# A change to a kernel

A Trainium2 kernel in raw Bass. Each change is traced through the code before it is run; then its result is given, and at the end why.

## The inputs

From the reference program:

~~~python
kernel_name = 'mk_adaln_ffn_d1_seqx_r4_dd4f9b'
_drawn_inputs = setup_inputs
def setup_inputs(seed: int=0):
    np.random.seed(seed)
    _w = jnp.asarray
    def _rec_inputs():
        import jax
        import jax.numpy as jnp
        _rk = jax.random.key(seed)
        x = -0.000125 + 0.9999 * jax.random.normal(jax.random.fold_in(_rk, 1), (8, 256, 1024), jnp.float32)
        _lenS = 256 - jax.random.randint(jax.random.fold_in(_rk, 7), (8,), 0, max(1, 256 // 4) + 1, jnp.int32)
        _lenS2 = 256 - jax.random.randint(jax.random.fold_in(_rk, 8), (8,), 0, max(1, 256 // 4) + 1, jnp.int32)
        itok_B_3_7 = jax.random.randint(jax.random.fold_in(_rk, 11), (8,), 3, 8, jnp.int32)
        return (x, itok_B_3_7)
    x, itok_B_3_7 = _rec_inputs()
    def _L0_cond_setup():
        import jax, jax.numpy as jnp
        import numpy as np
        MAX_LORAS, OUT, IN = (8, 1024, 1024)
        B, S = (4, 512)
        key = jax.random.key(seed)
        k1, k2, k3 = jax.random.split(key, 3)
        x = jax.random.normal(k1, (B, S, IN), dtype=jnp.float32)
        weight = jax.random.normal(k2, (MAX_LORAS, OUT, IN), dtype=jnp.float32) * 0.02
        adapter_ids = jax.random.randint(k3, (B,), 0, MAX_LORAS, dtype=jnp.int32)
        return {'x': x, 'weight': weight, 'adapter_ids': adapter_ids}
    _L0_cond_all = _L0_cond_setup()
    _L0_cond_in = {k: v for k, v in _L0_cond_all.items() if k in ('weight',)}
    del _L0_cond_all
    def _L0_ffn_setup():
        import jax, jax.numpy as jnp
        import numpy as np
        D_IN = 1024
        D_OUT = 1024
        RANK = 16
        NUM_EXPERTS = 8
        TOP_K = 2
        SCALING = 32.0 / RANK
        key = jax.random.key(seed)
        ks = jax.random.split(key, 6)
        x = jax.random.normal(ks[0], (4, 512, D_IN), dtype=jnp.float32)
        W_base = jax.random.normal(ks[1], (D_OUT, D_IN), dtype=jnp.float32) * (1.0 / np.sqrt(D_IN))
        b_base = jax.random.normal(ks[2], (D_OUT,), dtype=jnp.float32) * 0.01
        W_router = jax.random.normal(ks[3], (NUM_EXPERTS, D_IN), dtype=jnp.float32) * 0.01
        A_stack = jax.random.uniform(ks[4], (NUM_EXPERTS, RANK, D_IN), dtype=jnp.float32, minval=-1.0, maxval=1.0) * (1.0 / np.sqrt(D_IN))
        B_stack = jax.random.normal(ks[5], (NUM_EXPERTS, D_OUT, RANK), dtype=jnp.float32) * 0.02
        return {'x': x, 'W_base': W_base, 'b_base': b_base, 'W_router': W_router, 'A_stack': A_stack, 'B_stack': B_stack}
    _L0_ffn_all = _L0_ffn_setup()
    _L0_ffn_in = {k: v for k, v in _L0_ffn_all.items() if k in ('W_base', 'b_base', 'W_router', 'A_stack', 'B_stack')}
    del _L0_ffn_all
    return {'x': x, 'itok_B_3_7': itok_B_3_7, 'L0_cond_weight': _L0_cond_in['weight'], 'L0_ffn_W_base': _L0_ffn_in['W_base'], 'L0_ffn_b_base': _L0_ffn_in['b_base'], 'L0_ffn_W_router': _L0_ffn_in['W_router'], 'L0_ffn_A_stack': _L0_ffn_in['A_stack'], 'L0_ffn_B_stack': _L0_ffn_in['B_stack']}
def setup_inputs(seed=0):
    import zlib
    import numpy as np
    out = dict(_drawn_inputs(seed))
    spreads = {}
    factors = {'L0_ffn_b_base': 6.611}
    for name, (base, spread) in spreads.items():
        noise = np.random.default_rng([zlib.crc32(name.encode()), seed]).standard_normal(out[name].shape)
        drawn = base * np.exp(spread * noise) if base else spread * noise
        out[name] = jnp.asarray(drawn.astype(out[name].dtype))
    for name, factor in factors.items():
        out[name] = (out[name] * factor).astype(out[name].dtype)
    return out
~~~

## The kernel

This version passes the check below. Parts that the changes do not touch are left out, as marked.

~~~python
from contextlib import ExitStack
import concourse.bass as bass
import numpy as np
from concourse import mybir
from concourse.alu_op_type import AluOpType as ALU
F32 = mybir.dt.float32
F32R = mybir.dt.float32r
ACT = mybir.ActivationFunctionType
AX = mybir.AxisListType
P = 128
SEQS, TOK, D = 8, 256, 1024
KT = D // P
HT = KT // 2
EXPERTS, RANK = 8, 16
SCALING = 32.0 / RANK
PAIRS = SEQS // 2
PTOK = 2 * TOK
NQ = PTOK // P
GROUPS = 2
GSEQS = SEQS // GROUPS
SLOT = D
RAW = 6
WSLOTS = 4
OUTS = 12
HI, LO = 0, 1
CG = 4
NR = P // CG
C_ALL = EXPERTS * EXPERTS
P1, P2, P5, P6, P7, P4, P3 = range(7)
PRODUCTS = 7
R0, R1, R2 = 0, 2, 4
S_FROM = {P1: R0, P2: R1, P5: R1, P6: R1, P7: R0, P4: R2, P3: R1}
QUARTERS = [("A11", R0, (0, 0)), ("A12", R1, (0, 1)), ("A21", R2, (1, 0)), ("A22", R1, (1, 1)),
            ("A22b", R2, (1, 1)), ("A12b", R0, (0, 1))]
STARTS = 4
START = [("x", 0, 0), ("x", 0, 1), ("w", 0, 0), ("w", 0, 1), ("w", 0, 2), ("w", 0, 3)]
X0, X1, W0, W1 = range(STARTS)
ACT_MOVES = [(X0, 0, 4), (X1, 0, 4)]
SP_MOVES = [(W0, 0, 4), (W0, 4, 8), (W1, 0, 4), (W1, 4, 8)]
HI_PIECES = [(X0, 0, 2), (X0, 2, 4), (X1, 0, 2), (X1, 2, 4), (W0, 0, 2), (W0, 2, 4), (W0, 4, 8), (W1, 0, 4),
             (W1, 4, 8)]
LO_PIECES = [(X0, 0, 2), (X0, 2, 4), (X1, 0, 2), (X1, 2, 4), (W0, 0, 4), (W0, 4, 8), (W1, 0, 4), (W1, 4, 8)]
START_STEPS = [(0, 0, 8), (1, 0, 4), (1, 4, 8)]
WARM, WARM_N = 26, 2 * P
INNER = [(P1, "t1"), ("Y", "Y"), (P6, "t2"), (P5, "C22"), (P7, "t3"), (P3, "C12"), (P4, "C21")]
INNER_TILES = [(j, m) for j, _ in INNER for m in range(HT if j == "Y" else HT // 2)]
INNER_W = {P1: (0, 0), P2: (0, 1), P4: (1, 1)}
INNER_X = {P1: (0, 0), P2: (1, 0), P3: (1, 1)}
U_SUMS, V_SUMS = (P5, P6, P7, P3), (P5, P6, P7, P4)
U_PLACE = (P1, P2, P6, P5, P7, P3, P4)
def inner(g, j, m):
    return g * len(INNER_TILES) + INNER_TILES.index((j, m)) + 1
RESIDENT = {(0, 5): [("a", 0, 0)], (2, 5): [("b", 0, 0)]}
def step_ring(s, t):
    last = s % GSEQS == GSEQS - 1
# ... lines 56 to 76 left out
def slot_of(s, t):
    return (t + 2 * (s // GSEQS)) % WSLOTS
def pair_of(g, j):
    return (2 * j + 2 * g) % WSLOTS
def base_splits(g):
    def s(j):
        return [("S", g, (j, 0)), ("S", g, (j, 1))]
    def t(j):
        return [("T", g, (j, 0)), ("T", g, (j, 1))]
    n = GSEQS * (g + 1)
    last = g == GROUPS - 1
    return {"window": s(P2) + t(P2), P1: t(P5), P2: s(P5) + t(P6), P5: s(P6) + t(P7), P6: s(P7) + t(P4),
            P7: s(P4),
            P4: [("U", g, P1), ("U", g, P2)] + ([] if last else [("x", n, 0), ("x", n, 1)]) +
                [("V", g, P6), ("U", g, P6), ("V", g, P5), ("U", g, P5), ("V", g, P7)],
            P3: [("U", g, P7), ("U", g, P3), ("U", g, P4), ("V", g, P4)] +
                ([] if last else [("w", n, 0), ("w", n, 1), ("w", n, 2), ("w", n, 3)])}
def split_order():
    order = START[STARTS:]
    for g in range(GROUPS):
        for s in range(GSEQS * g, GSEQS * (g + 1)):
            for t in range(KT):
                order += step_splits(s, t)
        stages = base_splits(g)
        for stage in ("window", P1, P2, P5, P6, P7, P4, P3):
            order += stages[stage]
    return order
SPLIT = {key: n + 1 for n, key in enumerate(split_order())}
def sum_order():
    order = [("bd", 0, 0)]
    for g in range(GROUPS):
        for kind, j in (("T", P5), ("S", P5), ("T", P6), ("S", P6), ("T", P7), ("S", P7), ("T", P4), ("S", P3)):
            order += [(kind, g, (j, 0)), (kind, g, (j, 1))]
        order += [("V", g, P5), ("V", g, P6), ("U", g, P5), ("U", g, P6), ("V", g, P7), ("V", g, P4), ("U", g, P7),
                  ("U", g, P3)]
    return order
SUM = {key: n + 1 for n, key in enumerate(sum_order())}
def load_order():
# ... lines 115 to 124 left out
        for key in ring:
# ... lines 126 to 129 left out
LOADS = load_order()
LANDED = {}
for _n, (_key, _slot) in enumerate(LOADS):
    LANDED[_key] = (_slot, 16 * sum(q == _slot for _, q in LOADS[:_n + 1]))
def piece_count(pieces, i, k):
    return next(n + 1 for n, (j, a, b) in enumerate(pieces) if j == i and a <= k < b)
def tile_steps(i):
    return KT if START[i][0] == "w" else HT
FIRSTS = [(c, m) for c in ("t1", "t2", "t3", "C21") for m in range(HT)]
PASSES = [(c, m) for c in ("C11", "C22") for m in range(HT)]
def firsted(g, c, m):
    return g * len(FIRSTS) + FIRSTS.index((c, m)) + 1
def passed(g, c, m):
    return g * len(PASSES) + PASSES.index((c, m)) + 1
def with_residual(g, c, m):
    return 16 * (2 * g + (2 if c == "C21" else 1) if OUT_SLOT[c] + m < HT else g + 1)
def made(g, j, m):
    return g * (PRODUCTS - 1) * HT + j * HT + m + 1
OUT_SLOT = {"t1": 0, "C11": 0, "t2": 4, "C12": 4, "t3": 8, "C22": 8, "C21": 0}
OUT_HALF = {"t1": (0, 0), "C11": (0, 0), "t2": (0, 1), "C12": (0, 1), "t3": (1, 1), "C22": (1, 1), "C21": (1, 0)}
def build(nc, x, ids, w_cond, w_base, w_router, lora_a, lora_b, bias, consts, out):
    with ExitStack() as ctx:
        def sb(name, shape, dt=F32):
            return ctx.enter_context(nc.sbuf_tensor(name, shape, dt))
        def psum(name):
            return ctx.enter_context(nc.psum_tensor(name, [P, 512], F32))
        def sem(name):
            return ctx.enter_context(nc.semaphore(name))
        raw = sb("raw", [P, RAW, SLOT])
        x_hl = sb("x_hl", [P, 2, KT, 2, TOK], F32R)
        wc_hl = sb("wc_hl", [P, WSLOTS, 2, KT, P], F32R)
        xp = sb("xp", [P, 2, KT, PTOK])
        xc_hl = sb("xc_hl", [P, KT, 2, PTOK], F32R)
        a_hl = sb("a_hl", [P, 2, KT, P], F32R)
        b_hl = sb("b_hl", [P, 2, KT + HT, P], F32R)
        out_sb = sb("out_sb", [P, OUTS, PTOK])
# ... lines 166 to 185 left out
        before = const_sb[:].rearrange("p (e j) -> p e j", e=EXPERTS)
        bank_x = [psum(f"bank_x{m}") for m in range(HT)]
        bank_y = [psum(f"bank_y{m}") for m in range(HT)]
# ... lines 189 to 193 left out
        raw_in = [sem(f"raw_in{i}") for i in range(RAW)]
# ... lines 195 to 199 left out
        lo_done = sem("lo_done")
        summed = sem("summed")
# ... lines 202 to 216 left out
        product_done = sem("product_done")
        first_done = sem("first_done")
        pass_done = sem("pass_done")
        res_in = [sem(f"res_in{i}") for i in range(OUTS)]
        stored = [sem(f"stored{i}") for i in range(OUTS)]
        inner_done = sem("inner_done")
        inner_pass = sem("inner_pass")
        end_stored = [sem(f"end_stored{n}") for n in range(6)]
        block = ctx.enter_context(nc.Block())
        GATE_STEPS = 14
# ... lines 227 to 233 left out
        def t_plain(j):
            if j == P2:
                return xp[:, 0, HT:KT]
            return xp[:, 1, 0:HT] if j == P7 else xp[:, 0, 0:HT]
        def half(v, h):
            n = v.shape[1] // 2
            return v[:, h * n:(h + 1) * n]
        def w_quarter(r, c):
            return raw[:, R1 + r].rearrange("p (m k n) -> p m k n", m=2, k=HT)[:, :, 2 * c:2 * c + 2]
        def x_quarter(r, c):
            return xp[:, 1, HT + 2 * r:HT + 2 * r + 2, c * TOK:(c + 1) * TOK]
        def u_plain(j):
            if j in INNER_W:
                return w_quarter(*INNER_W[j])
            return xp[:, 0, HT:KT].rearrange("p k n -> p (k n)") \
                .rearrange("p (q m k n) -> p q m k n", q=4, m=2, k=2)[:, U_SUMS.index(j)]
        def v_plain(j):
            return xp[:, 1, 0:HT].rearrange("p k n -> p (k n)") \
                .rearrange("p (q k n) -> p q k n", q=4, k=2)[:, V_SUMS.index(j)]
        def u_split(g, j, hl):
            q = U_PLACE.index(j)
            if q < 4:
                v = wc_hl[:, pair_of(g, P3) + q // 2, hl, q % 2 * HT:(q % 2 + 1) * HT]
            else:
                v = xc_hl[:, 0:HT].rearrange("p k h n -> p (k h n)") \
                    .rearrange("p (q h i n) -> p q h i n", q=4, h=2, i=HT)[:, q - 4, hl]
            return v.rearrange("p (m k) n -> p m k n", m=2)
        def v_split(j, hl):
            if j in INNER_X:
                r, c = INNER_X[j]
                return xc_hl[:, HT + 2 * r:HT + 2 * r + 2, hl, c * TOK:(c + 1) * TOK]
            return x_hl[:, 1].rearrange("p k h n -> p (k h n)") \
                .rearrange("p (q h k n) -> p q h k n", q=4, h=2, k=2)[:, V_SUMS.index(j), hl]
        def split_dst(key, hl):
            kind, i, j = key
            if kind in ("U", "V"):
                return u_split(i, j, hl) if kind == "U" else v_split(j, hl)
            if kind == "w":
                return wc_hl[:, slot_of(i, j), hl]
            if kind == "x":
                return x_hl[:, i % 2, HT * j:HT * (j + 1), hl, :]
            if kind == "S":
                return wc_hl[:, pair_of(i, j[0]) + j[1], hl]
            if kind == "T":
                return half(t_buffer(j[0]), j[1])[:, :, hl]
            if kind == "a":
                return a_hl[:, hl]
            return b_hl[:, hl, 0:KT] if kind == "b" else b_hl[:, hl, KT:]
        def split_src(key):
            kind, i, j = key
            if kind in ("U", "V"):
                return u_plain(j) if kind == "U" else v_plain(j)
            if kind == "T":
                return half(t_plain(j[0]), j[1])
            if kind == "S":
                slot = S_FROM[j[0]] + j[1]
            else:
                slot = LANDED[("b", 0, 0) if kind == "bd" else key][0]
            v = raw[:, slot].rearrange("p (k n) -> p k n", n=TOK if kind == "x" else P)
            return v[:, 0:HT] if kind == "bd" else v
# ... lines 294 to 303 left out
        def _(sp):
# ... lines 305 to 346 left out
            for n, (j, i, m, a, b) in enumerate(ends):
                sp.wait_ge(inner_pass, inner(g, j, i))
                nc.sync.dma_start(out[2 * g + 1, m, :, a:b], out_sb[:, o + m, a:b]).then_inc(end_stored[n], 16)
            for o in range(OUTS):
                in_c12 = OUT_SLOT["C12"] <= o < OUT_SLOT["C12"] + HT
                sp.wait_ge(stored[o], 16 * (2 * GROUPS if o < HT else GROUPS - 1 if in_c12 else GROUPS))
            for s in end_stored:
                sp.wait_ge(s, 16)
        @block.gpsimd
        def _(pool):
            nc.gpsimd.memset(gate_pad[:], 0.0).then_inc(gate_clear, 1)
            pool.wait_ge(cond_done, 3)
            nc.gpsimd.dma_start(wr_sb[:], w_router).then_inc(wr_in, 16)
            nc.gpsimd.dma_start(const_sb[:], consts).then_inc(consts_in, 16)
            nc.gpsimd.dma_start(bias_sb[:], bias).then_inc(bias_in, 16)
            def residual(g, c, m):
                pool.wait_ge(first_done, firsted(g, c, m))
                oh, n = OUT_HALF[c]
                p = 2 * g + n
                src = x[2 * p:2 * p + 2, oh, :, m * TOK:(m + 1) * TOK].rearrange("b p n -> p b n")
                o = OUT_SLOT[c] + m
                nc.gpsimd.dma_start(out_sb[:, o].rearrange("p (b n) -> p b n", b=2), src, accum_op=ALU.add) \
                    .then_inc(res_in[o], 16)
            def store(g, c, m):
                oh, n = OUT_HALF[c]
                o = OUT_SLOT[c] + m
                if c == "C12":
                    pool.wait_ge(inner_pass, inner(g, P3, m) if m < 2 else inner(g, P4, m - 2))
                elif c == "C21":
                    pool.wait_ge(res_in[o], with_residual(g, c, m))
                else:
                    pool.wait_ge(pass_done, passed(g, c, m))
# ... lines 379 to 408 left out
        def _(act):
            def hi(key):
                kind, i, j = key
                if key in SUM:
                    act.wait_ge(summed, SUM[key])
                elif kind == "S":
                    name = {P1: "A11", P2: "A12", P4: "A22b"}[j[0]]
                    slot, landed = LANDED[name, i, j[1]]
                    act.wait_ge(raw_in[slot], landed)
                elif kind == "U":
                    act.wait_ge(summed, SUM["S", i, (P3, 1)])
                elif kind != "T":
                    slot, landed = LANDED[key]
                    act.wait_ge(raw_in[slot], landed)
                if kind == "S" and j[0] >= P5:
                    act.wait_ge(product_done, made(i, j[0] - 2, 2 * j[1] + 1))
                if kind == "T" and j[0] in (P6, P7, P4):
                    act.wait_ge(product_done, made(i, {P6: P1, P7: P2, P4: P5}[j[0]], HT - 1))
                if kind == "U":
                    q = U_PLACE.index(j)
                    act.wait_ge(product_done, made(i, P7, q // 2 * 2 + 1) if q < 4 else made(i, P4, HT - 1))
                if kind == "V":
                    act.wait_ge(product_done, made(i, P7, HT - 1))
                if kind == "x" and i and i % GSEQS == 0:
                    act.wait_ge(product_done, made(i // GSEQS - 1, P6, HT - 1))
                if kind == "x" and i > GSEQS and i % GSEQS == 1:
                    act.wait_ge(product_done, made(i // GSEQS - 1, P7, HT - 1))
                if kind == "w" and i and i % GSEQS == 0 and j < 4:
                    before = i // GSEQS - 1
                    if j < 2:
                        act.wait_ge(product_done, made(before, P4, 2 * j + 1))
                    else:
                        act.wait_ge(inner_done, inner(before, "Y", 1) if j == 2 else inner(before, P5, 1))
                nc.scalar.copy(split_dst(key, HI), split_src(key)).then_inc(hi_done, 1)
            def first_pass(g, c, m):
                o = OUT_SLOT[c] + m
                j = {"t1": P1, "t2": P6, "t3": P7, "C21": P4}[c]
                i = HT * OUT_HALF[c][0] + m
                if c == "C21":
                    act.wait_ge(stored[o], 16 * (2 * g + 1))
                elif g:
                    act.wait_ge(stored[o], 16 * g * (2 if o < HT else 1))
                act.wait_ge(product_done, made(g, j, m))
                nc.scalar.activation(out_sb[:, o], bank_x[m][:], ACT.Identity, bias=bias_sb[:, i:i + 1]) \
                    .then_inc(first_done, 1)
# ... lines 454 to 471 left out
            for g in range(GROUPS):
# ... lines 473 to 495 left out
                def his(keys):
                    for key in keys:
                        hi(key)
                his(stages[P1])
                if g == 0:
                    act.wait_ge(bias_in, 16)
                first_pass(g, "t1", 0)
                first_pass(g, "t1", 1)
# ... lines 504 to 508 left out
                his(stages[P5])
                his(stages[P6][:2])
                first_pass(g, "t2", 0)
                his(stages[P6][2:])
                for m in range(1, HT):
                    first_pass(g, "t2", m)
                his(stages[P7])
                for m in range(HT - 1):
                    first_pass(g, "t3", m)
                his(stages[P4][:1])
                first_pass(g, "t3", HT - 1)
                n = len(stages[P4]) - 5
                his(stages[P4][1:n])
                first_pass(g, "C21", 0)
                his(stages[P4][n:n + 2])
                first_pass(g, "C21", 1)
                his(stages[P4][n + 2:n + 4])
                first_pass(g, "C21", 2)
                his(stages[P4][n + 4:])
                first_pass(g, "C21", 3)
                his(stages[P3])
        @block.vector
        def _(dve):
            nc.vector.memset(h_hl[:, HI, 0, 0:WARM_N].bitcast(F32), 0.0).then_inc(warm_clear, 1)
            def lo(key):
                dve.wait_ge(hi_done, SPLIT[key])
                nc.vector.tensor_tensor(split_dst(key, LO), split_src(key), split_dst(key, HI).bitcast(F32),
                                        ALU.subtract).then_inc(lo_done, 1)
            def total(dst, a, b, op):
                nc.vector.tensor_tensor(dst, a, b, op).then_inc(summed, 1)
            def t_sum(j):
                for h in range(2):
                    x11, x21 = half(xp[:, 0, 0:HT], h), half(xp[:, 0, HT:KT], h)
                    x12, x22 = half(xp[:, 1, 0:HT], h), half(xp[:, 1, HT:KT], h)
                    if j == P5:
                        total(x11, x12, x11, ALU.subtract)
                    elif j == P6:
                        total(x11, x22, x11, ALU.subtract)
                    elif j == P7:
                        total(x12, x22, x12, ALU.subtract)
                    else:
                        total(x11, x21, x11, ALU.subtract)
            def s_sum(g, j):
                for h in range(2):
                    r0, r1, r2 = raw[:, R0 + h], raw[:, R1 + h], raw[:, R2 + h]
                    if j == P5:
                        for name in ("A21", "A22"):
                            slot, landed = LANDED[name, g, h]
                            dve.wait_ge(raw_in[slot], landed)
                        total(r1, r2, r1, ALU.add)
                    elif j == P6:
                        total(r1, r1, r0, ALU.subtract)
                    elif j == P7:
                        total(r0, r0, r2, ALU.subtract)
                    else:
                        slot, landed = LANDED["A12b", g, h]
                        dve.wait_ge(raw_in[slot], landed)
                        total(r1, r0, r1, ALU.subtract)
            def last_pass(g, c, m):
                o = OUT_SLOT[c] + m
                dve.wait_ge(product_done, made(g, {"C11": P2, "C22": P7}[c], m))
                dve.wait_ge(res_in[o], with_residual(g, {"C11": "t1", "C22": "t3"}[c], m))
                nc.vector.tensor_tensor(out_sb[:, o], bank_y[m][:], out_sb[:, o], ALU.add).then_inc(pass_done, 1)
            def u_sum(g, j):
                dve.wait_ge(summed, SUM["U", g, {P6: P5, P3: P6}[j]] if j in (P6, P3) else SUM["S", g, (P3, 1)])
                a, b, op = {P5: (w_quarter(1, 0), w_quarter(1, 1), ALU.add),
                            P6: (u_plain(P5), w_quarter(0, 0), ALU.subtract),
                            P7: (w_quarter(0, 0), w_quarter(1, 0), ALU.subtract),
                            P3: (w_quarter(0, 1), u_plain(P6), ALU.subtract)}[j]
                total(u_plain(j), a, b, op)
            def v_sum(g, j):
                if j in (P6, P4):
                    dve.wait_ge(summed, SUM["V", g, {P6: P5, P4: P6}[j]])
                a, b = {P5: (x_quarter(0, 1), x_quarter(0, 0)), P6: (x_quarter(1, 1), v_plain(P5)),
                        P7: (x_quarter(1, 1), x_quarter(0, 1)), P4: (x_quarter(1, 0), v_plain(P6))}[j]
                total(v_plain(j), a, b, ALU.subtract)
            def inner_passed(g, j, m):
                o = OUT_SLOT["C12"]
                if (j, m) in ((P1, 0), (P1, 1), ("Y", 2), ("Y", 3)):
                    dve.wait_ge(res_in[o + m], with_residual(g, "t2", m))
                else:
                    dve.wait_ge(inner_pass, {"Y": inner(g, P1, m % 2), P6: inner(g, "Y", m % 2),
                                             P5: inner(g, "Y", 2 + m % 2), P7: inner(g, P5, m % 2),
                                             P3: inner(g, P6, m % 2), P4: inner(g, "Y", 2 + m % 2)}[j])
                dve.wait_ge(inner_done, inner(g, j, m))
                if j == "Y":
                    dst, ps = out_sb[:, o + m], bank_y[m][:]
                else:
                    c = 0 if j in (P1, P4) else TOK
                    dst = out_sb[:, o + m + (0 if j in (P1, P6, P3) else 2), c:c + TOK]
                    ps = bank_x[m + (2 if j in (P5, P3) else 0)][:, 0:TOK]
                nc.vector.tensor_tensor(dst, ps, dst, ALU.add).then_inc(inner_pass, 1)
            def last_stages(g):
                def los(*keys):
                    for key in keys:
                        lo(key)
                n = GSEQS * (g + 1)
                last = g == GROUPS - 1
                los(("U", g, P1))
# ... lines 608 to 717 left out
            for g in range(GROUPS):
# ... lines 719 to 766 left out
                t_sum(P4)
                for key in stages[P6][2:]:
                    lo(key)
                for key in stages[P7]:
                    lo(key)
                s_sum(g, P3)
                last_stages(g)
        @block.tensor
        def _(pe):
            def product(ps, w_hi, w_lo, v_hi, v_lo, start, stop, resumed=False):
                nc.tensor.matmul(ps, w_hi, v_hi, start=start, stop=False, skip_group_check=resumed)
                nc.tensor.matmul(ps, w_hi, v_lo, start=False, stop=False, skip_group_check=resumed)
                return nc.tensor.matmul(ps, w_lo, v_hi, start=False, stop=stop, skip_group_check=resumed)
            def cond_bank(s, t):
                c = s * KT + t
                if s % GSEQS == 0 and t < HT:
                    if s:
                        pe.wait_ge(inner_pass, inner(s // GSEQS - 1, P4 if t < 2 else P3, t % 2))
                else:
                    pe.wait_ge(xc_summed, c - HT + 1)
# ... lines 787 to 840 left out
            def lora_down(p):
                if p == 0:
                    pe.wait_ge(lo_done, SPLIT["a", 0, 0])
                for k in range(KT):
                    if k == 0 or k >= KT - 2:
                        pe.wait_ge(xc_lo, p * (2 * KT) + KT + (KT - 2 if k == 0 else k + 1))
                    mm = product(ps_h[:], a_hl[:, HI, k], a_hl[:, LO, k], xc_hl[:, k, HI], xc_hl[:, k, LO],
                                 k == 0, k == KT - 1)
                mm.then_inc(h_done, 1)
            def lora_up(ps, i, n):
                return product(ps, b_hl[:, HI, i], b_hl[:, LO, i], h_hl[:, n, HI], h_hl[:, n, LO], False, True,
                               resumed=True)
            def wait_bank(g, j, m):
# ... lines 854 to 857 left out
                elif j in (P5, P6, P7, P4):
                    if j == P5:
                        pe.wait_ge(pass_done, passed(g, "C11", m))
                    else:
                        pe.wait_ge(first_done, firsted(g, {P6: "t1", P7: "t2", P4: "t3"}[j], m))
            def inner_tile(g, j, m, ps, resumed):
                pe.wait_ge(lo_done, SPLIT["U", g, j])
                if j not in INNER_X:
                    pe.wait_ge(lo_done, SPLIT["V", g, j])
                for k in range(2):
                    mm = product(ps, u_split(g, j, HI)[:, m, k], u_split(g, j, LO)[:, m, k], v_split(j, HI)[:, k],
                                 v_split(j, LO)[:, k], not resumed and k == 0, k == 1, resumed=resumed)
                return mm
            def third(g):
                for j, m in INNER_TILES:
                    if j == "Y":
                        pe.wait_ge(pass_done, passed(g, "C22", m))
                        if m < 2:
                            inner_tile(g, P2, m, bank_y[m][:, 0:TOK], True)
                        mm = lora_up(bank_y[m][:], KT + m, 1)
                    else:
                        b = m + (2 if j in (P5, P3) else 0)
                        if j in (P1, P5):
                            pe.wait_ge(first_done, firsted(g, "C21", b))
                        else:
                            pe.wait_ge(inner_pass, inner(g, {P6: P1, P7: P6, P4: P7, P3: P5}[j], m))
                        mm = inner_tile(g, j, m, bank_x[b][:, 0:TOK], j not in (P1, P5))
                    mm.then_inc(inner_done, 1)
            def second(g, j):
                ps = bank_x if j in (P1, P6, P7, P4) else bank_y
                first = j in (P1, P2, P5)
                v = t_buffer(j)
                for m in range(HT):
                    if m % 2 == 0:
                        pe.wait_ge(lo_done, SPLIT["S", g, (j, m // 2)])
                    wait_bank(g, j, m)
                    for k in range(HT):
                        if m == 0 and k % 2 == 0:
                            pe.wait_ge(lo_done, SPLIT["T", g, (j, k // 2)])
                        w = pair_of(g, j) + m // 2
                        i = m % 2 * HT + k
                        mm = product(ps[m][:], wc_hl[:, w, HI, i], wc_hl[:, w, LO, i], v[:, k, HI], v[:, k, LO],
                                     first and k == 0, k == HT - 1, resumed=not first)
                    if j == P2:
                        if m == 0:
                            pe.wait_ge(lo_done, SPLIT["bd", 0, 0])
                        mm = lora_up(bank_y[m][:], m, 0)
                    if j == P7:
                        if m == 0:
                            pe.wait_ge(h_split, 2 * g + 2)
                        mm = lora_up(bank_y[m][:], HT + m, 1)
                    if j == P4:
                        mm = lora_up(bank_x[m][:], HT + m, 0)
                    mm.then_inc(product_done, 1)
# ... lines 912 to 914 left out
            for g in range(GROUPS):
# ... lines 916 to 921 left out
                    if s % 2:
                        router(s // 2)
                        lora_down(s // 2)
                for j in (P1, P2, P5, P6, P7, P4):
                    second(g, j)
                third(g)
def kernel(x, itok_B_3_7, L0_cond_weight, L0_ffn_W_base, L0_ffn_b_base, L0_ffn_W_router, L0_ffn_A_stack,
           L0_ffn_B_stack):
    import concourse.bacc as bacc
# ... lines 931 to 957 left out
    args = [nc.dram_tensor(n, a.shape, mybir.dt.from_np(a.dtype), kind="ExternalInput").ap()
            for n, a in arrays.items()]
    out = nc.dram_tensor("out", (PAIRS, KT, P, PTOK), F32, kind="ExternalOutput").ap()
# ... lines 961 to 964 left out
~~~

## The check

Each version is built for the chip and then run in the instruction-level simulator with its race detector on. The run must end, and the outputs must be finite and agree with the reference within bounds. A version can fail by a data race, a semaphore race, a deadlock, NaN or inf, wrong values, a read of memory that it has not written, or a refusal by the build. The simulator fills memory that was never written with NaN and refuses most reads of bytes that still belong to an earlier tile. The race detector takes semaphore waits and drains, with what follows from them, as order. Queue order serves between TensorE's matmuls and transposes, except in the row-tile case below; on another engine it does not order a compute instruction's write after an earlier compute instruction's read, whatever the distance. It also counts as data races, when nothing orders them, two engines on one PSUM bank and 32-partition quadrant, reads included; two matmuls from different row tiles of one tiling mode into one bank and quadrant; and two Pool instructions in which different Q7 cores both read or both write the same 16 partitions, the cores being counted from each operand's start partition. A wait on an engine's compute instruction covers its earlier compute instructions. Most reads of SBUF or PSUM bytes last written under another tensor's name are refused, padding included.

## Change 1, to the kernel above

~~~diff
--- before.py
+++ after.py
@@ -47,7 +47,10 @@
 INNER_W = {P1: (0, 0), P2: (0, 1), P4: (1, 1)}
 INNER_X = {P1: (0, 0), P2: (1, 0), P3: (1, 1)}
 U_SUMS, V_SUMS = (P5, P6, P7, P3), (P5, P6, P7, P4)
+FOUR_TILES = [(j, m) for j in (P1, P2, P6, P5, P7, P3, P4) for m in range(HT // 2)]
 U_PLACE = (P1, P2, P6, P5, P7, P3, P4)
+def four(j, m):
+    return FOUR_TILES.index((j, m)) + 1
 def inner(g, j, m):
     return g * len(INNER_TILES) + INNER_TILES.index((j, m)) + 1
 RESIDENT = {(0, 5): [("a", 0, 0)], (2, 5): [("b", 0, 0)]}
@@ -85,12 +88,20 @@
         return [("T", g, (j, 0)), ("T", g, (j, 1))]
     n = GSEQS * (g + 1)
     last = g == GROUPS - 1
-    return {"window": s(P2) + t(P2), P1: t(P5), P2: s(P5) + t(P6), P5: s(P6) + t(P7), P6: s(P7) + t(P4),
-            P7: s(P4),
-            P4: [("U", g, P1), ("U", g, P2)] + ([] if last else [("x", n, 0), ("x", n, 1)]) +
-                [("V", g, P6), ("U", g, P6), ("V", g, P5), ("U", g, P5), ("V", g, P7)],
-            P3: [("U", g, P7), ("U", g, P3), ("U", g, P4), ("V", g, P4)] +
-                ([] if last else [("w", n, 0), ("w", n, 1), ("w", n, 2), ("w", n, 3)])}
+    out = {"window": s(P2) + t(P2), P1: t(P5), P2: s(P5) + t(P6), P5: s(P6) + t(P7)}
+    if last:
+        out[P6] = s(P7)
+        out[P7] = [("v", g, j) for j in (P1, P2, P6, P5)] + [("u", g, j) for j in (P1, P2, P6, P5)] + \
+            [("v", g, j) for j in (P7, P3, P4)] + [("u", g, P7), ("U", g, P1), ("U", g, P2)]
+        out[P4] = [("u", g, P3), ("u", g, P4), ("V", g, P6), ("U", g, P6), ("V", g, P5), ("U", g, P5)]
+        out[P3] = [("V", g, P7), ("U", g, P7), ("U", g, P3), ("U", g, P4), ("V", g, P4)]
+    else:
+        out[P6] = s(P7) + t(P4)
+        out[P7] = s(P4)
+        out[P4] = [("U", g, P1), ("U", g, P2), ("x", n, 0), ("x", n, 1), ("V", g, P6), ("U", g, P6), ("V", g, P5),
+                   ("U", g, P5), ("V", g, P7)]
+        out[P3] = [("U", g, P7), ("U", g, P3), ("U", g, P4), ("V", g, P4)] + [("w", n, t) for t in range(4)]
+    return out
 def split_order():
     order = START[STARTS:]
     for g in range(GROUPS):
@@ -105,10 +116,16 @@
 def sum_order():
     order = [("bd", 0, 0)]
     for g in range(GROUPS):
-        for kind, j in (("T", P5), ("S", P5), ("T", P6), ("S", P6), ("T", P7), ("S", P7), ("T", P4), ("S", P3)):
+        for kind, j in (("T", P5), ("S", P5), ("T", P6), ("S", P6), ("T", P7), ("S", P7), ("T", P4)):
             order += [(kind, g, (j, 0)), (kind, g, (j, 1))]
-        order += [("V", g, P5), ("V", g, P6), ("U", g, P5), ("U", g, P6), ("V", g, P7), ("V", g, P4), ("U", g, P7),
-                  ("U", g, P3)]
+        if g == GROUPS - 1:
+            order += [("V", g, j) for j in V_SUMS] + [("v", g, j) for j in V_SUMS]
+        order += [("S", g, (P3, 0)), ("S", g, (P3, 1))]
+        if g == GROUPS - 1:
+            order += [("u", g, j) for j in U_SUMS] + [("U", g, j) for j in U_SUMS]
+        else:
+            order += [("V", g, P5), ("V", g, P6), ("U", g, P5), ("U", g, P6), ("V", g, P7), ("V", g, P4), ("U", g, P7),
+                      ("U", g, P3)]
     return order
 SUM = {key: n + 1 for n, key in enumerate(sum_order())}
 def load_order():
@@ -219,6 +236,8 @@
         pass_done = sem("pass_done")
         res_in = [sem(f"res_in{i}") for i in range(OUTS)]
         stored = [sem(f"stored{i}") for i in range(OUTS)]
+        four_done = sem("four_done")
+        four_pass = sem("four_pass")
         inner_done = sem("inner_done")
         inner_pass = sem("inner_pass")
         end_stored = [sem(f"end_stored{n}") for n in range(6)]
@@ -238,36 +257,60 @@
         def half(v, h):
             n = v.shape[1] // 2
             return v[:, h * n:(h + 1) * n]
-        def w_quarter(r, c):
-            return raw[:, R1 + r].rearrange("p (m k n) -> p m k n", m=2, k=HT)[:, :, 2 * c:2 * c + 2]
-        def x_quarter(r, c):
-            return xp[:, 1, HT + 2 * r:HT + 2 * r + 2, c * TOK:(c + 1) * TOK]
-        def u_plain(j):
+        def w_quarter(first, r, c):
+            return raw[:, first + r].rearrange("p (m k n) -> p m k n", m=2, k=HT)[:, :, 2 * c:2 * c + 2]
+        def x_quarter(i, k0, r, c):
+            return xp[:, i, k0 + 2 * r:k0 + 2 * r + 2, c * TOK:(c + 1) * TOK]
+        def w_sum(v, q):
+            return v.rearrange("p (q m k n) -> p q m k n", q=4, m=2, k=2)[:, q]
+        def x_sum(v, q):
+            return v.rearrange("p (q k n) -> p q k n", q=4, k=2)[:, q]
+        def plain_buffer(i, k0):
+            return xp[:, i, k0:k0 + HT].rearrange("p k n -> p (k n)")
+        def split_quarter(v, q, hl):
+            return v.rearrange("p k h n -> p (k h n)").rearrange("p (q h n) -> p q h n", q=4, h=2)[:, q, hl]
+        def u_plain(g, kind, j):
             if j in INNER_W:
-                return w_quarter(*INNER_W[j])
-            return xp[:, 0, HT:KT].rearrange("p k n -> p (k n)") \
-                .rearrange("p (q m k n) -> p q m k n", q=4, m=2, k=2)[:, U_SUMS.index(j)]
-        def v_plain(j):
-            return xp[:, 1, 0:HT].rearrange("p k n -> p (k n)") \
-                .rearrange("p (q k n) -> p q k n", q=4, k=2)[:, V_SUMS.index(j)]
-        def u_split(g, j, hl):
+                return w_quarter(R1 if kind == "U" else R2, *INNER_W[j])
+            q = U_SUMS.index(j)
+            if kind == "u":
+                return w_sum(raw[:, R0:R0 + 2].rearrange("p s n -> p (s n)"), q)
+            return w_sum(plain_buffer(0, 0 if g == GROUPS - 1 else HT), q)
+        def v_plain(kind, j):
+            if kind == "v" and j in INNER_X:
+                return x_quarter(0, 0, *INNER_X[j])
+            q = V_SUMS.index(j)
+            return x_sum(plain_buffer(0, HT) if kind == "v" else plain_buffer(1, 0), q)
+        def u_split(g, kind, j, hl):
             q = U_PLACE.index(j)
             if q < 4:
-                v = wc_hl[:, pair_of(g, P3) + q // 2, hl, q % 2 * HT:(q % 2 + 1) * HT]
+                v = wc_hl[:, pair_of(g, P3 if kind == "U" else P4) + q // 2, hl, q % 2 * HT:(q % 2 + 1) * HT]
+                return v.rearrange("p (m k) n -> p m k n", m=2)
+            if kind == "U":
+                v = split_quarter(xc_hl[:, 0:HT], q - 4, hl)
             else:
-                v = xc_hl[:, 0:HT].rearrange("p k h n -> p (k h n)") \
-                    .rearrange("p (q h i n) -> p q h i n", q=4, h=2, i=HT)[:, q - 4, hl]
-            return v.rearrange("p (m k) n -> p m k n", m=2)
-        def v_split(j, hl):
-            if j in INNER_X:
+                v = split_quarter(x_hl[:, 0], 3, hl) if j == P7 else split_quarter(x_hl[:, 1], 0 if j == P3 else 1, hl)
+            return v.rearrange("p (m k n) -> p m k n", m=2, k=2)
+        def v_split(g, kind, j, hl):
+            if kind == "V" and j in INNER_X:
                 r, c = INNER_X[j]
                 return xc_hl[:, HT + 2 * r:HT + 2 * r + 2, hl, c * TOK:(c + 1) * TOK]
-            return x_hl[:, 1].rearrange("p k h n -> p (k h n)") \
-                .rearrange("p (q h k n) -> p q h k n", q=4, h=2, k=2)[:, V_SUMS.index(j), hl]
+            if kind == "v":
+                first = (P1, P2, P6, P5)
+                v = split_quarter(xc_hl[:, 0:HT], first.index(j), hl) if j in first else \
+                    split_quarter(x_hl[:, 0], (P7, P3, P4).index(j), hl)
+            elif g < GROUPS - 1:
+                v = split_quarter(x_hl[:, 1], V_SUMS.index(j), hl)
+            else:
+                v = {P6: split_quarter(x_hl[:, 1], 2, hl), P5: split_quarter(x_hl[:, 1], 3, hl),
+                     P7: split_quarter(xc_hl[:, 0:HT], 3, hl), P4: split_quarter(x_hl[:, 0], 0, hl)}[j]
+            return v.rearrange("p (k n) -> p k n", k=2)
         def split_dst(key, hl):
             kind, i, j = key
-            if kind in ("U", "V"):
-                return u_split(i, j, hl) if kind == "U" else v_split(j, hl)
+            if kind in ("U", "u"):
+                return u_split(i, kind, j, hl)
+            if kind in ("V", "v"):
+                return v_split(i, kind, j, hl)
             if kind == "w":
                 return wc_hl[:, slot_of(i, j), hl]
             if kind == "x":
@@ -281,8 +324,10 @@
             return b_hl[:, hl, 0:KT] if kind == "b" else b_hl[:, hl, KT:]
         def split_src(key):
             kind, i, j = key
-            if kind in ("U", "V"):
-                return u_plain(j) if kind == "U" else v_plain(j)
+            if kind in ("U", "u"):
+                return u_plain(i, kind, j)
+            if kind in ("V", "v"):
+                return v_plain(kind, j)
             if kind == "T":
                 return half(t_plain(j[0]), j[1])
             if kind == "S":
@@ -360,7 +405,10 @@
             nc.gpsimd.dma_start(const_sb[:], consts).then_inc(consts_in, 16)
             nc.gpsimd.dma_start(bias_sb[:], bias).then_inc(bias_in, 16)
             def residual(g, c, m):
-                pool.wait_ge(first_done, firsted(g, c, m))
+                if c == "C21" and g == GROUPS - 1:
+                    pool.wait_ge(four_pass, four(P3, m) if m < 2 else four(P4, m - 2))
+                else:
+                    pool.wait_ge(first_done, firsted(g, c, m))
                 oh, n = OUT_HALF[c]
                 p = 2 * g + n
                 src = x[2 * p:2 * p + 2, oh, :, m * TOK:(m + 1) * TOK].rearrange("b p n -> p b n")
@@ -415,6 +463,11 @@
                     name = {P1: "A11", P2: "A12", P4: "A22b"}[j[0]]
                     slot, landed = LANDED[name, i, j[1]]
                     act.wait_ge(raw_in[slot], landed)
+                elif kind == "u":
+                    slot, landed = LANDED["A22b", i, INNER_W[j][0]]
+                    act.wait_ge(raw_in[slot], landed)
+                elif kind == "v":
+                    act.wait_ge(summed, SUM["T", i, (P4, 1)])
                 elif kind == "U":
                     act.wait_ge(summed, SUM["S", i, (P3, 1)])
                 elif kind != "T":
@@ -424,11 +477,23 @@
                     act.wait_ge(product_done, made(i, j[0] - 2, 2 * j[1] + 1))
                 if kind == "T" and j[0] in (P6, P7, P4):
                     act.wait_ge(product_done, made(i, {P6: P1, P7: P2, P4: P5}[j[0]], HT - 1))
-                if kind == "U":
+                if kind in ("U", "u"):
                     q = U_PLACE.index(j)
-                    act.wait_ge(product_done, made(i, P7, q // 2 * 2 + 1) if q < 4 else made(i, P4, HT - 1))
+                    if q < 4:
+                        act.wait_ge(product_done, made(i, P7 if kind == "U" else P6, q // 2 * 2 + 1))
+                    elif kind == "u":
+                        act.wait_ge(product_done, made(i, P6 if j == P7 else P7, HT - 1))
+                    elif i < GROUPS - 1:
+                        act.wait_ge(product_done, made(i, P4, HT - 1))
+                    else:
+                        act.wait_ge(four_done, four(P5, 1))
+                if kind == "v":
+                    act.wait_ge(product_done, made(i, P6 if j in (P7, P3, P4) else P5, HT - 1))
                 if kind == "V":
-                    act.wait_ge(product_done, made(i, P7, HT - 1))
+                    if i == GROUPS - 1 and j in (P7, P4):
+                        act.wait_ge(four_done, four(P5 if j == P7 else P7, 1))
+                    else:
+                        act.wait_ge(product_done, made(i, P7, HT - 1))
                 if kind == "x" and i and i % GSEQS == 0:
                     act.wait_ge(product_done, made(i // GSEQS - 1, P6, HT - 1))
                 if kind == "x" and i > GSEQS and i % GSEQS == 1:
@@ -509,6 +574,25 @@
                 his(stages[P5])
                 his(stages[P6][:2])
                 first_pass(g, "t2", 0)
+                if g == GROUPS - 1:
+                    his(stages[P7][:2])
+                    first_pass(g, "t2", 1)
+                    his(stages[P7][2:4])
+                    first_pass(g, "t2", 2)
+                    his(stages[P7][4:6])
+                    first_pass(g, "t2", 3)
+                    his(stages[P7][6:10])
+                    first_pass(g, "t3", 0)
+                    his(stages[P7][10:12])
+                    first_pass(g, "t3", 1)
+                    first_pass(g, "t3", 2)
+                    his(stages[P7][12:])
+                    first_pass(g, "t3", 3)
+                    for m in range(HT):
+                        first_pass(g, "C21", m)
+                    his(stages[P4])
+                    his(stages[P3])
+                    continue
                 his(stages[P6][2:])
                 for m in range(1, HT):
                     first_pass(g, "t2", m)
@@ -517,14 +601,13 @@
                     first_pass(g, "t3", m)
                 his(stages[P4][:1])
                 first_pass(g, "t3", HT - 1)
-                n = len(stages[P4]) - 5
-                his(stages[P4][1:n])
+                his(stages[P4][1:4])
                 first_pass(g, "C21", 0)
-                his(stages[P4][n:n + 2])
+                his(stages[P4][4:6])
                 first_pass(g, "C21", 1)
-                his(stages[P4][n + 2:n + 4])
+                his(stages[P4][6:8])
                 first_pass(g, "C21", 2)
-                his(stages[P4][n + 4:])
+                his(stages[P4][8:])
                 first_pass(g, "C21", 3)
                 his(stages[P3])
         @block.vector
@@ -569,19 +652,39 @@
                 dve.wait_ge(product_done, made(g, {"C11": P2, "C22": P7}[c], m))
                 dve.wait_ge(res_in[o], with_residual(g, {"C11": "t1", "C22": "t3"}[c], m))
                 nc.vector.tensor_tensor(out_sb[:, o], bank_y[m][:], out_sb[:, o], ALU.add).then_inc(pass_done, 1)
-            def u_sum(g, j):
-                dve.wait_ge(summed, SUM["U", g, {P6: P5, P3: P6}[j]] if j in (P6, P3) else SUM["S", g, (P3, 1)])
-                a, b, op = {P5: (w_quarter(1, 0), w_quarter(1, 1), ALU.add),
-                            P6: (u_plain(P5), w_quarter(0, 0), ALU.subtract),
-                            P7: (w_quarter(0, 0), w_quarter(1, 0), ALU.subtract),
-                            P3: (w_quarter(0, 1), u_plain(P6), ALU.subtract)}[j]
-                total(u_plain(j), a, b, op)
-            def v_sum(g, j):
+            def u_sum(g, j, kind="U"):
+                r = R1 if kind == "U" else R2
+                if kind == "u":
+                    for h in range(2):
+                        slot, landed = LANDED["A22b", g, h]
+                        dve.wait_ge(raw_in[slot], landed)
+                dve.wait_ge(summed, SUM[kind, g, {P6: P5, P3: P6}[j]] if j in (P6, P3) else SUM["S", g, (P3, 1)])
+                a, b, op = {P5: (w_quarter(r, 1, 0), w_quarter(r, 1, 1), ALU.add),
+                            P6: (u_plain(g, kind, P5), w_quarter(r, 0, 0), ALU.subtract),
+                            P7: (w_quarter(r, 0, 0), w_quarter(r, 1, 0), ALU.subtract),
+                            P3: (w_quarter(r, 0, 1), u_plain(g, kind, P6), ALU.subtract)}[j]
+                total(u_plain(g, kind, j), a, b, op)
+            def v_sum(g, j, kind="V"):
+                i, k0 = (1, HT) if kind == "V" else (0, 0)
                 if j in (P6, P4):
-                    dve.wait_ge(summed, SUM["V", g, {P6: P5, P4: P6}[j]])
-                a, b = {P5: (x_quarter(0, 1), x_quarter(0, 0)), P6: (x_quarter(1, 1), v_plain(P5)),
-                        P7: (x_quarter(1, 1), x_quarter(0, 1)), P4: (x_quarter(1, 0), v_plain(P6))}[j]
-                total(v_plain(j), a, b, ALU.subtract)
+                    dve.wait_ge(summed, SUM[kind, g, {P6: P5, P4: P6}[j]])
+                elif kind == "v":
+                    dve.wait_ge(summed, SUM["T", g, (P4, 1)])
+                x11, x12, x21, x22 = (x_quarter(i, k0, r, c) for r in range(2) for c in range(2))
+                a, b = {P5: (x12, x11), P6: (x22, v_plain(kind, P5)), P7: (x22, x12), P4: (x21, v_plain(kind, P6))}[j]
+                total(v_plain(kind, j), a, b, ALU.subtract)
+            def four_passed(g, j, m):
+                o = OUT_SLOT["C21"]
+                t = m + (2 if j in (P5, P7, P4) else 0)
+                if j in (P1, P6, P5, P4):
+                    dve.wait_ge(first_done, firsted(g, "C21", t))
+                else:
+                    dve.wait_ge(four_pass, four({P2: P1, P7: P5, P3: P6}[j], m))
+                dve.wait_ge(four_done, four(j, m))
+                c = 0 if j in (P1, P2, P4) else TOK
+                dst = out_sb[:, o + t, c:c + TOK]
+                ps = bank_x[m + (2 if j in (P2, P5, P3) else 0)][:, 0:TOK]
+                nc.vector.tensor_tensor(dst, ps, dst, ALU.add).then_inc(four_pass, 1)
             def inner_passed(g, j, m):
                 o = OUT_SLOT["C12"]
                 if (j, m) in ((P1, 0), (P1, 1), ("Y", 2), ("Y", 3)):
@@ -598,10 +701,54 @@
                     dst = out_sb[:, o + m + (0 if j in (P1, P6, P3) else 2), c:c + TOK]
                     ps = bank_x[m + (2 if j in (P5, P3) else 0)][:, 0:TOK]
                 nc.vector.tensor_tensor(dst, ps, dst, ALU.add).then_inc(inner_pass, 1)
+            def los(*keys):
+                for key in keys:
+                    lo(key)
+            def fours(g, *js):
+                for j in js:
+                    for m in range(2):
+                        four_passed(g, j, m)
+            def inners(g, *js):
+                for j in js:
+                    for m in range(HT if j == "Y" else 2):
+                        inner_passed(g, j, m)
+            def last_stages_four(g):
+                for j in V_SUMS:
+                    v_sum(g, j)
+                for j in V_SUMS:
+                    v_sum(g, j, "v")
+                los(*stages[P7][:4])
+                s_sum(g, P3)
+                for j in U_SUMS:
+                    u_sum(g, j, "u")
+                los(*stages[P7][4:12])
+                for j in U_SUMS:
+                    u_sum(g, j)
+                last_pass(g, "C22", 0)
+                los(*stages[P7][12:])
+                last_pass(g, "C22", 1)
+                los(*stages[P4][:2])
+                fours(g, P1, P2)
+                last_pass(g, "C22", 2)
+                fours(g, P6)
+                los(*stages[P4][2:4])
+                fours(g, P5)
+                last_pass(g, "C22", 3)
+                fours(g, P7)
+                los(*stages[P4][4:5])
+                fours(g, P3)
+                los(*stages[P4][5:])
+                fours(g, P4)
+                los(*stages[P3][:1])
+                inners(g, P1)
+                los(*stages[P3][1:2])
+                inner_passed(g, "Y", 0)
+                los(*stages[P3][2:4])
+                for m in range(1, HT):
+                    inner_passed(g, "Y", m)
+                los(*stages[P3][4:])
+                inners(g, P6, P5, P7, P3, P4)
             def last_stages(g):
-                def los(*keys):
-                    for key in keys:
-                        lo(key)
                 n = GSEQS * (g + 1)
                 last = g == GROUPS - 1
                 los(("U", g, P1))
@@ -767,6 +914,9 @@
                 t_sum(P4)
                 for key in stages[P6][2:]:
                     lo(key)
+                if g == GROUPS - 1:
+                    last_stages_four(g)
+                    continue
                 for key in stages[P7]:
                     lo(key)
                 s_sum(g, P3)
@@ -860,28 +1010,44 @@
                         pe.wait_ge(pass_done, passed(g, "C11", m))
                     else:
                         pe.wait_ge(first_done, firsted(g, {P6: "t1", P7: "t2", P4: "t3"}[j], m))
-            def inner_tile(g, j, m, ps, resumed):
-                pe.wait_ge(lo_done, SPLIT["U", g, j])
-                if j not in INNER_X:
-                    pe.wait_ge(lo_done, SPLIT["V", g, j])
+            def inner_tile(g, kind, j, m, ps, resumed):
+                pe.wait_ge(lo_done, SPLIT[kind, g, j])
+                tok = "V" if kind == "U" else "v"
+                if (tok, g, j) in SPLIT:
+                    pe.wait_ge(lo_done, SPLIT[tok, g, j])
+                w_hi, w_lo = u_split(g, kind, j, HI), u_split(g, kind, j, LO)
+                v_hi, v_lo = v_split(g, tok, j, HI), v_split(g, tok, j, LO)
                 for k in range(2):
-                    mm = product(ps, u_split(g, j, HI)[:, m, k], u_split(g, j, LO)[:, m, k], v_split(j, HI)[:, k],
-                                 v_split(j, LO)[:, k], not resumed and k == 0, k == 1, resumed=resumed)
+                    mm = product(ps, w_hi[:, m, k], w_lo[:, m, k], v_hi[:, k], v_lo[:, k], not resumed and k == 0,
+                                 k == 1, resumed=resumed)
                 return mm
+            def fourth(g):
+                for m in range(HT):
+                    pe.wait_ge(first_done, firsted(g, "t3", m))
+                    lora_up(bank_x[m][:], HT + m, 0).then_inc(product_done, 1)
+                for j, m in FOUR_TILES:
+                    b = m + (2 if j in (P2, P5, P3) else 0)
+                    if j in (P1, P2):
+                        pe.wait_ge(first_done, firsted(g, "C21", b))
+                    else:
+                        pe.wait_ge(four_pass, four({P6: P1, P5: P2, P7: P6, P4: P7, P3: P5}[j], m))
+                    inner_tile(g, "u", j, m, bank_x[b][:, 0:TOK], j not in (P1, P2, P5)).then_inc(four_done, 1)
             def third(g):
                 for j, m in INNER_TILES:
                     if j == "Y":
                         pe.wait_ge(pass_done, passed(g, "C22", m))
                         if m < 2:
-                            inner_tile(g, P2, m, bank_y[m][:, 0:TOK], True)
+                            inner_tile(g, "U", P2, m, bank_y[m][:, 0:TOK], True)
                         mm = lora_up(bank_y[m][:], KT + m, 1)
                     else:
                         b = m + (2 if j in (P5, P3) else 0)
-                        if j in (P1, P5):
+                        if j in (P1, P5) and g == GROUPS - 1:
+                            pe.wait_ge(four_pass, four(P4 if j == P1 else P3, m))
+                        elif j in (P1, P5):
                             pe.wait_ge(first_done, firsted(g, "C21", b))
                         else:
                             pe.wait_ge(inner_pass, inner(g, {P6: P1, P7: P6, P4: P7, P3: P5}[j], m))
-                        mm = inner_tile(g, j, m, bank_x[b][:, 0:TOK], j not in (P1, P5))
+                        mm = inner_tile(g, "U", j, m, bank_x[b][:, 0:TOK], j not in (P1, P5))
                     mm.then_inc(inner_done, 1)
             def second(g, j):
                 ps = bank_x if j in (P1, P6, P7, P4) else bank_y
@@ -922,8 +1088,12 @@
                     if s % 2:
                         router(s // 2)
                         lora_down(s // 2)
-                for j in (P1, P2, P5, P6, P7, P4):
+                for j in (P1, P2, P5, P6, P7):
                     second(g, j)
+                if g == GROUPS - 1:
+                    fourth(g)
+                else:
+                    second(g, P4)
                 third(g)
 def kernel(x, itok_B_3_7, L0_cond_weight, L0_ffn_W_base, L0_ffn_b_base, L0_ffn_W_router, L0_ffn_A_stack,
            L0_ffn_B_stack):
~~~

### Trace

1. The hunks in order.
 - `FOUR_TILES`, `four`: 14 tiles, numbered 1 to 14.
 - `base_splits`: for g=1 the T and S splits of P4 become seven `u` and seven `v` splits. g=0 keeps its lists.
 - `sum_order`: for g=1 V, v, S(P3), u, U.
 - Semaphores `four_done` and `four_pass`.
 - Views: quarters of raw R0, R1, R2, of xp, and of x_hl[0], x_hl[1], xc_hl[0:HT], wc_hl.
 - `residual`: C21 of g=1 waits on `four_pass`.
 - ACT `hi` waits, and the g=1 order.
 - DVE sums, `four_passed`, `last_stages_four`.
 - PE `inner_tile`, `fourth`, `third`, and the product loop, banks bank_x[0..3].

2. Shapes. `split_quarter(x_hl[:, 0], ...)` covers 8·2·256 = 4096 elements, so q=4, h=2 leaves 512: 2×256 for tokens, 2·2·128 for weights. xc_hl[:,0:HT] is 4·2·512 = 4096, the same. `plain_buffer` is 4·512 = 2048 and raw[:,0:2] is 2048, so a quarter is 512. Both fit `w_sum` and `x_sum`. All new operands are SBUF, or one PSUM input with an SBUF one, which VectorE may take.

3. Algebra of `fourth`. FOUR order is P1, P2, P6, P5, P7, P3, P4. Banks 0,1 hold P1, then +P6, +P7, +P4. Banks 2,3 hold P2, then P5 afresh (`j not in (P1, P2, P5)`), then +P3. `four_passed` adds P1 and P2 to (tile m, columns 0); P1+P6 and P5+P3 to (m, TOK); P5 and P1+P6+P7 to (m+2, TOK); P1+P6+P7+P4 to (m+2, 0). That is the pattern of the outer products. Operands are R2 (A22b) quarters and xp[0,0:HT], which `t_sum(P4)` leaves as T4. The t3 part and the LoRA term reach out_sb through `first_pass(C21)` before P1 restarts the bank.

4. Bank hazards. Lora_up on bank m waits `first_done` t3,m. P1 on b=0,1 and P2 on b=2,3 wait `first_done` C21,b. P6 waits `four_pass` P1, P5 waits P2, P7 waits P6, P4 waits P7, P3 waits P5. `third` P1 waits four(P4,m) = 13,14, and P5 waits four(P3,m) = 11,12. A start clears a whole bank, as the Trainium skill's PSUM page says of `first_mm`; no other live group is in that bank. The lora_up without start finds bits set by P7. Closed.

5. Output tile hazards. (m,0): P2 waits four_pass P1. (m,TOK): P6 waits first_done, P3 waits P6. (m+2,TOK): P5 waits first_done, P7 waits P5. (m+2,0): P4 waits first_done. The residual for m=0 waits 11, for m=3 waits four(P4,1)=14. DVE calls `fours` in the order P1,P2,P6,P5,P7,P3,P4, so these counts mean those tiles.

6. Split destinations for g=1. wc_hl: pair_of(1,P4) = (10+2)%4 = 0, the pair of P6 (8%4). `made(i, P6, q//2*2+1)` gives tile 1 for P1,P2 and tile 3 for P6,P5. U uses pair 14%4 = 2, that of P7. xc_hl[0:HT] takes v P1,P2,P6,P5 after made(P5,3). x_hl[0] takes v P7,P3,P4 in quarters 0..2 and u P7 in 3, after P6. x_hl[1] takes u P3,P4 in 0,1 and V P6,P5 in 2,3, after P7. `t_buffer` is left out; the previous waits (T(P4) after P5, x after P6 and P7, V after P7) agree with this assignment.

7. Reuse. U P7,P3,P4 overwrite xc quarters 0,1,2, formerly v P1,P2,P6; they wait four(P5,1)=8, past those tiles. V P7 overwrites v P5's quarter 3, also after 8. V P4 overwrites x_hl[0] quarter 0 (v P7) after four(P7,1)=10. Closed.

8. Plain buffers. Does `u_sum(U)` destroy T4 too soon? It writes xp[0] rows 0..3. V P3's counterpart v P3 reads rows 2,3 in `los(*stages[P7][4:12])`, earlier. U P5 writes only row 0, whose readers precede `s_sum(P3)`, and it waits SUM of S(P3,1). U P6 waits SUM of U P5, which covers the v P3 subtract; U P7 (row 2) and U P3 (row 3) come after that wait. The u sums write raw slots 0,1 after S(P3,1), the last reader of A12b. R2 reads wait the A22b landings. The v sums write xp[0,HT:KT] after `SUM["T", g, (P4, 1)]`, past `t_sum(P4)`'s reads of x21.

9. Does V P5 race? It writes xp[1] row 0 with no wait of its own, and now precedes `s_sum(P3)`. Row 0 was read by lo of T(P7,0). Queue order does not serve for that write. The lo of S(P7) waits its hi, which waits `summed` of S(P7); that covers the T(P7) subtract if `s_sum(P7)` follows it on DVE. That placement is among the lines left out (719 to 766). So the printed lines give a plausible chain, not a full one. V P6 waits V P5, so only this first write depends on it.

10. Sum counts. DVE runs V P5,P6,P7,P4, the same for v, S(P3) twice, u P5,P6,P7,P3, then U. `sum_order` lists exactly that. V P6 waits on its own kind's P5 sum, and P4 on its own kind's P6 sum.

11. Split counts. stages[P7] has 4+4+3+1+2 = 14 keys. ACT takes [:2],[2:4],[4:6],[6:10],[10:12],[12:]; DVE [:4],[4:12],[12:]. stages[P4] has 6, DVE 2+2+1+1; stages[P3] has 5, DVE 1+1+2+1. stages[P6][2:] is empty for g=1, so nothing is doubled. Removed T and S keys of P4 have no printed wait left for g=1: `second(g, P4)` is skipped.

12. Deadlock. DVE in `los[4:12]` needs hi of u P7, behind first_pass(t3,0), which needs P7 tile 0; P7 needs first_done t2, S(P7) and T(P7), and h_split; the printed ones are all earlier. hi of u P6 needs the u sums, which need only los[:4] and loads. Then last_pass C22,0 needs the residual of t3,0. los(P4[:2]) needs hi after four C21 passes; those need lora_up m after t3,m and the C11 store. fours(P1,P2) need u and v splits already made. Last trips: P3 needs u P3, P4 needs u P4, both done. hi V P7 needs four_done 8, hi V P4 needs 10, both reached before DVE waits on them. Pool's order of residuals is left out; C21 after t3 follows the first_done order, and DVE needs no C21 residual.

13. Product counts. `fourth` increments product_done four times, as P4 did, so made(1,P4,m) stays true. `inner_tile` for V P1..P3 finds no SPLIT key and uses xc_hl[HT:], untouched by the new splits. `third` keeps inner order P1,Y,P6,P5,P7,P3,P4, matching DVE.

14. Weighing. No printed line yields a fault. The riskiest access is V P5's early write of xp[1] row 0, closed through hi_done and `summed` of S(P7) if the unseen order is the natural one; next is U's overwrite of T4, closed by the wait on U P5. The forecast is a pass, with a data race at step 9 as the main alternative.

Verdict before the run: it passes the check (chance of passing: 76 in 100).

### Result

The version passed the check.

## Why change 1 passed

A near version failed with a data race:

~~~text
PsumBankConflict: PSUM bank conflict (core 0): DVE READ(bank_x0) and the earlier PE WRITE(bank_x0) both use PSUM bank 0, partitions 0-31, and nothing orders them: the earlier instruction is PE instruction #1988 and engine DVE is only synchronized with PE instructions through #1976.
Prior Instruction I-4991 :  PE Matmult out=[dt.float32@bank_x0_set+256:[[512, 128], [1, 256]]] in=[dt.float32r@xc_hl_set+1280:[[8192, 128], [1, 256]], dt.float32r@wc_hl_set+1664:[[8192, 128], [1, 128]]] start_tensor_calc=False stop_tensor_calc=True tile_size=(128, 128) tile_position=(0, 0)  update:S[four_done]++1
[cut]
~~~

From that version to this one:

~~~diff
--- before.py
+++ after.py
@@ -684,5 +684,5 @@
                 c = 0 if j in (P1, P2, P4) else TOK
                 dst = out_sb[:, o + t, c:c + TOK]
-                ps = bank_x[m + 2][:, 0:TOK] if j in (P5, P3) else bank_x[m][:, TOK:] if j == P2 else bank_x[m][:, 0:TOK]
+                ps = bank_x[m + (2 if j in (P2, P5, P3) else 0)][:, 0:TOK]
                 nc.vector.tensor_tensor(dst, ps, dst, ALU.add).then_inc(four_pass, 1)
             def inner_passed(g, j, m):
@@ -1027,11 +1027,10 @@
                     lora_up(bank_x[m][:], HT + m, 0).then_inc(product_done, 1)
                 for j, m in FOUR_TILES:
-                    b = m + (2 if j in (P5, P3) else 0)
-                    if j in (P1, P2, P5):
+                    b = m + (2 if j in (P2, P5, P3) else 0)
+                    if j in (P1, P2):
                         pe.wait_ge(first_done, firsted(g, "C21", b))
                     else:
-                        pe.wait_ge(four_pass, four({P6: P1, P7: P6, P4: P7, P3: P5}[j], m))
-                    ps = bank_x[b][:, TOK:] if j == P2 else bank_x[b][:, 0:TOK]
-                    inner_tile(g, "u", j, m, ps, j not in (P1, P5)).then_inc(four_done, 1)
+                        pe.wait_ge(four_pass, four({P6: P1, P5: P2, P7: P6, P4: P7, P3: P5}[j], m))
+                    inner_tile(g, "u", j, m, bank_x[b][:, 0:TOK], j not in (P1, P2, P5)).then_inc(four_done, 1)
             def third(g):
                 for j, m in INNER_TILES:
~~~

The easiest place to break is PSUM sharing in `fourth`. PE issues both P1 tiles and then both P2 tiles, with no wait between them on DVE's drains of P1. `b = m + (2 if j in (P2, P5, P3) else 0)` puts P1 in bank_x[0..1] and P2 in bank_x[2..3], so P2 cannot touch a bank that DVE is draining for P1. Later reuse is guarded by `four_pass`: P6 waits for P1's drain, and P5, which restarts banks 2 and 3, waits for P2's.

The near version put P2 at `bank_x[b][:, TOK:]` with b = m and waited only on `first_done`. The message names a PE write at `bank_x0_set+256`, an update of `four_done`, and operands at `xc_hl_set+1280` and `wc_hl_set+1664`. These offsets decode to v P2 HI, k=1, and u P2 LO, m=0, k=1: the last matmul of tile (P2, 0). DVE was synchronized only through #1976. That is 12 matmuls before #1988, or two six-matmul tiles, which fits the end of (P1, 0). The DVE read is likely `four_passed` for (P1, 0).

The stated check and the Trainium skill's PSUM page give the same rule: two engines on one bank and 32-partition quadrant need an order, even on disjoint columns.

On a chip. No chip run of this version is shown, and a pass in the simulator leaves that open.

The trace in hindsight. The forecast was right. Step 4 decided it: it placed "P1 on b=0,1 and P2 on b=2,3" and matched every later bank reuse to a `four_pass` wait. The tile counts 8, 10, 11 and 14, the split counts 14, 6 and 5, and the pairs 0 and 2 all recount. Step 9 rested on the unseen placement of `s_sum(P7)`, step 6 partly on the unseen `t_buffer`, and step 12 on the unseen Pool order. The pass settles those doubts for the simulator's check. Step 14 ranked V P5's write as the riskiest; the near version shows that the P1/P2 bank split was a closer danger.

To carry over. When a change adds PSUM tiles that one engine fills while another drains, check each undrained tile's bank and quadrant, not its columns. Any tile written before the drain of its predecessor is waited for needs a different bank or quadrant, unless that drain is itself ordered after the tile's write.
